# A change to a kernel

A Trainium2 kernel in raw Bass. Each change is traced through the code before it is run; then its result is given, and at the end why.

## The inputs

The reference program's inputs, by name, type and shape:

~~~text
x: float32 [4, 1024, 256]
ctx_768: float32 [4, 77, 192]
L0_attn_wq: float32 [256, 256]
L0_attn_wk: float32 [256, 256]
L0_attn_wv: float32 [256, 256]
L0_attn_wo: float32 [256, 256]
L0_xattn_Wq: float32 [256, 1024]
L0_xattn_Wk: float32 [192, 1024]
L0_xattn_Wv: float32 [192, 1024]
L0_xattn_Wo: float32 [1024, 256]
L0_xattn_bo: float32 [256]
L0_ffn_Wr: float32 [256, 8]
L0_ffn_br: float32 [8]
L0_ffn_W1: float32 [8, 256, 1024]
L0_ffn_b1: float32 [8, 1024]
L0_ffn_W2: float32 [8, 1024, 256]
L0_ffn_b2: float32 [8, 256]
~~~

## The kernel

This version passes the check below. Parts that the changes do not touch are left out, as marked.

~~~python
from contextlib import ExitStack
import concourse.bass as bass
from concourse import mybir
F32 = mybir.dt.float32
BF16 = mybir.dt.bfloat16
I32 = mybir.dt.int32
U32 = mybir.dt.uint32
ALU = mybir.AluOpType
ACT = mybir.ActivationFunctionType
AX = mybir.AxisListType.X
P = 128
EPS = 1e-5
NORM_MIN = 64.0
DENOM_MIN = 1e-6
def decoder_layer(nc, x, ctx_in, wq, wk, wv, wo, Wq, Wk, Wv, Wo, bo, Wr, br, W1, b1, W2, b2, out):
    B, N, C = x.shape
    H = 16
    D = C // H
    S = 32
    NK, CE = ctx_in.shape[1:]
    CEH = CE // 2
    INNER = Wq.shape[1]
    E, _, FF = W1.shape
    T = N // P
    CT = C // P
    G = H // 4
    QW = 512
    QH = N // QW
    QUADS = G * QH * T
    HP = H // 2
    FT = FF // P
    NKEY = H * NK
    PT = -(-NKEY // P)
    LAST = NKEY - (PT - 1) * P
    ctx = ExitStack()
    with ctx:
        def sb(name, shape, dt=F32):
            return ctx.enter_context(nc.sbuf_tensor(name, shape, dt))
        ident = sb("ident", [P, P])
        ident16 = sb("ident16", [P, P], BF16)
        wqkvT = sb("wqkvT", [P, CT, 3 * C])
        woT = sb("woT", [P, G, C])
# ... lines 43 to 46 left out
        den_pick = sb("den_pick", [P, P])
        x_raw = sb("x_raw", [P, T, C])
        x_res = sb("x_res", [P, T, C])
        x_hat = sb("x_hat", [P, T, C])
        xT = sb("xT", [P, CT, N])
# ... lines 52 to 58 left out
        NF, NS = D + 2, 6
        KR = NS * NF
# ... lines 61 to 68 left out
        rest = sb("rest", [P, 2, T * 4, NF])
        hT = arena_b[:, :].rearrange("p (f n) -> p f n", f=FT)
        oT = sb("oT", [P, G, N])
        qT = oT
        NBUF = 3
# ... lines 74 to 97 left out
        norms = sb("norms", [P, 2, G, T, 4])
        one_minus = sb("one_minus", [P, 2, G, T, 4])
        inv = sb("inv", [P, 2, G, T, 4])
        recip_den = x_hat[:, 0:QW // C, :].rearrange("p t c -> p (t c)")
        stats, meanvar, std, rstd = (sb(n, [P, 2, T, w]) for n, w in (("stats", 6), ("meanvar", 2), ("std", 1), ("rstd", 1)))
        norm_low = sb("norm_low", [P, 1])
        low1 = sb("low1", [1, 1])
# ... lines 105 to 115 left out
        n_dram = nc.dram_tensor("n_rows_dram", (B, NKEY, C), F32, kind="Internal").ap()
        m_dram = nc.dram_tensor("m_cols_dram", (B, C, NKEY), F32, kind="Internal").ap()
# ... lines 118 to 120 left out
        SETS = (("n", 0, 0), ("m", 0, 1), ("n", 1, 0), ("m", 1, 1), ("n", 2, 0), ("n", 3, 1))
        def stored_before(n, st):
            return sum(which == st for _, _, which in SETS[:n])
        PS = ctx.enter_context(nc.psum_tensor("PS", [P, 8, 512], F32))
        PER = dict(
            x_in=16, presets=4, f_stats=1, f_std=1, f_xhat=T, f_tr=T, f_xt=T,
            qk=T, v=T, squares=T, qk_out=T, norm=T, v_out=T,
            nlow=1, nlowT=1, flag=1, scaled=2,
            trq=2 * G, q_ready=2 * G, gmat=G, g_ready=G, f_split=4, f_tr6=8, f_op_ready=8,
            split=4 * (G - 1), tr6=8 * (G - 1), op_ready=8 * (G - 1),
            sc_act=QUADS, sc_dve=QUADS, squared=QUADS, z_out=QUADS, z_sq=QUADS, rooted=QUADS, pv=QUADS,
            acc_out=G * QH, den=G * QH, rden=2 * G * QH, o_ready=G * QH,
            x_res_free=1, oproj=T, o_res=T,
            stats=2, std=2, xhat=2 * T, tr=2 * T, xt=2 * T,
            mn_in=48, bo_added=1,
            xsc=T, xmax=T, shifted=T, xexp=T, xsum=T, xinv=T, xnorm=T, ptr=3 * T, pt_out=3 * T, xo=T, x_res=T,
            xs=1, rsc=1, route=1, w1_in=32, w2_in=32, b1_tr=1, b1_out=1, b2_added=1,
# ... lines 138 to 140 left out
        sem = {k: ctx.enter_context(nc.semaphore("s_" + k)) for k in PER}
        once = {k: ctx.enter_context(nc.semaphore("s_" + k)) for k in
                ("weights", "setup", "wtr", "wtr_out", "kvx", "kvx_out", "mn", "m_out", "n_out", "stored0", "stored1")}
        SETUP_STEPS = 13
        go, gone, stored = (ctx.enter_context(nc.semaphore("s_" + k)) for k in ("go", "gone", "stored"))
        hand = {k: ctx.enter_context(nc.semaphore("s_gen_" + k)) for k in
# ... lines 147 to 149 left out
        def after(eng, name, n):
            assert 0 < n <= PER[name]
            eng.wait_ge(sem[name], n)
        def all_batches(eng, batch):
            with eng.Fori(0, B - 1) as b:
                batch(b, b + 1)
            batch(B - 1, None)
        def batch_end(eng):
            eng.drain().then_inc(sem["batch_done"], 1)
            eng.wait_ge(go, 1)
            eng.sem_inc(gone, 1)
        def take(eng, name):
            eng.wait_ge(hand[name], 1)
            eng.sem_clear(hand[name])
        def every_key_tile(eng, body):
            with eng.Fori(0, QH) as qh:
                with eng.Fori(0, T) as kt:
                    for j in range(4):
                        body(qh, kt, j)
        def load_flag(eng):
            return eng.value_load(fast_flag[0:1, 0:1], min_val=0, max_val=1)
        SIDE = {f: [("qT", 2 * f - 12), ("qT", 2 * f - 11)] for f in range(6, 10)}
        SIDE.update({f: [("Gm", f - 10)] for f in range(10, 14)})
        N_WEIGHT_DMAS = 3 + CT * G + 1 + 2 + 1 + 3 + 1
# ... lines 174 to 204 left out
            def load_x(b):
                sp.dma_start(x_raw[:, :, :], x[bass.ds(b, 1)].rearrange("a (t p) c -> p (a t) c", p=P)
                             ).then_inc(sem["x_in"], 16)
            def all_meet():
                after(sp, "batch_done", 4)
                sp.sem_clear(range(first, last_sem + 1))
                sp.sem_inc(go, 1)
                sp.wait_ge(gone, 4)
                sp.sem_clear(go)
                sp.sem_clear(gone)
# ... lines 215 to 217 left out
                sp.sem_inc(sem["x_res_free"], 1)
# ... lines 219 to 247 left out
            def setup(ins):
                done[0] += 1
                ins.then_inc(once["setup"], 1)
                pool.wait_ge(once["setup"], done[0])
# ... lines 252 to 268 left out
            def front():
                flat = feat.rearrange("p w g t j s -> p (w g t j) s")
                half = flat.shape[1] // 2
                presets = ((flat[:, :, D + 3:S], 0.0), (flat[:, :, D + 2:D + 3], 1.0),
                           (flat[:, 0:half, D + 1:D + 2], 1.0), (flat[:, half:2 * half, D:D + 1], 2.0))
                for i, (places, value) in enumerate(presets):
                    pool.memset(places, value).then_inc(sem["presets"], 1)
                    after(pool, "presets", i + 1)
# ... lines 277 to 298 left out
        def _(act):
# ... lines 300 to 320 left out
            for n, (kind, i, st) in enumerate(SETS):
# ... lines 322 to 326 left out
                for k in range(H // 2):
                    at += 1
                    act.wait_ge(once["mn"], at)
                    heads = 4 * (k // 2) + k % 2
                    act.activation(n_stage[st][:, heads:heads + 3:2, :],
                                   PS[0:NK, 4 + k % 4, :].rearrange("p (h o) -> p h o", h=2), ACT.Copy
                                   ).then_inc(once["n_out"], 1)
            def layer_norm_std(i):
                after(act, "stats", i + 1)
                act.activation(std[:, 0, :, 0], meanvar[:, 0, :, 1], ACT.Sqrt, bias=EPS).then_inc(sem["std"], 1)
            def xT_out(i, t):
                after(act, "tr", i * T + t + 1)
                act.activation(xT[:, :, t * P:(t + 1) * P], PS[:, t % 2, 0:C].rearrange("p (c n) -> p c n", c=CT),
                               ACT.Copy).then_inc(sem["xt"], 1)
            def front_std():
                after(act, "f_stats", 1)
                act.activation(std[:, 1, :, 0], meanvar[:, 1, :, 1], ACT.Sqrt, bias=EPS).then_inc(sem["f_std"], 1)
            def front_transposed():
                for t in range(T):
                    after(act, "f_tr", t + 1)
                    act.activation(xT_next[:, :, t * P:(t + 1) * P], PS[:, t % 2, 0:C].rearrange("p (c n) -> p c n", c=CT),
                                   ACT.Copy).then_inc(sem["f_xt"], 1)
            def front_projected():
                for t in range(T):
                    after(act, "qk", t + 1)
                    if t >= 2:
                        after(act, "norm", t - 1)
                    src = PS[:, 2 + t % 2, :]
                    act.activation(sq[:, t % 2, :], src, ACT.Square).then_inc(sem["squares"], 1)
                    if t == 0:
                        after(act, "presets", 4)
                    act.activation(feat[:, 0, :, t, :, 0:D], src[:, 0:C].rearrange("p (g j d) -> p g j d", g=G, j=4), ACT.Copy)
                    act.activation(feat[:, 1, :, t, :, 0:D], src[:, C:2 * C].rearrange("p (g j d) -> p g j d", g=G, j=4),
                                   ACT.Copy, scale=-4.0).then_inc(sem["qk_out"], 1)
            def front_qT(f):
                g, half = f // 2, f % 2
                after(act, "trq", f + 1)
                act.activation(qT[:, g, half * 512:(half + 1) * 512], PS[:, 6 + f % 2, :], ACT.Copy
                               ).then_inc(sem["q_ready"], 1)
            def batch(b, nxt):
                def square(q):
                    after(act, "sc_act", q + 1)
                    if q >= NBUF:
                        after(act, "pv", q - NBUF + 1)
                    act.activation(root[:, q % NBUF, 0:2 * QW],
                                   PS[:, 2 * (q % 2):2 * (q % 2) + 2, :].rearrange("p j q -> p (j q)"),
                                   ACT.Square, bias=1.0).then_inc(sem["squared"], 1)
                def take_root(q):
                    after(act, "squared", q + 1)
                    after(act, "z_sq", q + 1)
                    act.activation(root[:, q % NBUF, :], root[:, q % NBUF, :], ACT.Sqrt, bias=-1.0
                                   ).then_inc(sem["rooted"], 1)
                def general_roots(qh, kt, j):
                    take(act, "u")
                    act.activation(g_root, g_u, ACT.Sqrt)
                    act.activation(g_root2, g_u, ACT.Sqrt, bias=2.0).then_inc(hand["roots"], 1)
                fast = load_flag(act)
                with act.If(fast == 1):
# ... lines 385 to 389 left out
                with act.Else():
                    for g in range(G):
                        every_key_tile(act, general_roots)
                layer_norm_std(0)
                for t in range(T):
                    xT_out(0, t)
                def p_out(t, i):
                    n = min(4, PT - 4 * i)
                    after(act, "ptr", 3 * t + i + 1)
                    act.activation(pT[:, t % 2, 4 * i:4 * i + n, :],
                                   PS[:, 4 + (3 * t + i) % 2, 0:n * P].rearrange("p (i q) -> p i q", i=n), ACT.Copy
                                   ).then_inc(sem["pt_out"], 1)
                for t in range(T + 1):
                    if t == T and nxt is not None:
# ... lines 404 to 411 left out
                        act.activation(prob[:, t % 3, :], prob[:, t % 3, :], ACT.Exp).then_inc(sem["xexp"], 1)
                if nxt is not None:
                    front_transposed()
                layer_norm_std(1)
                for t in range(T):
                    xT_out(1, t)
                if nxt is not None:
# ... lines 419 to 422 left out
                for f in range(2 * FT):
                    after(act, "h_prod", f + 1)
                    act.activation(hT[:, f // 2, (f % 2) * 512:(f % 2 + 1) * 512], PS[:, f % 4, :], ACT.Relu,
                                   bias=b1_sb[:, f // 2:f // 2 + 1]).then_inc(sem["h_out"], 1)
                    if nxt is not None:
                        for kind, i in SIDE.get(f, ()):
# ... lines 429 to 439 left out
        def _(dve):
            at = 0
            for n, (kind, i, st) in enumerate(SETS):
# ... lines 443 to 447 left out
                for k in range(H):
                    at += 1
                    dve.wait_ge(once["mn"], at)
                    dve.tensor_scalar(m_stage[:, :, k, :], PS[:, k % 4, 0:B * NK].rearrange("p (b k) -> p b k", b=B),
                                      float(INNER // H) ** -0.5, None, ALU.mult).then_inc(once["m_out"], 1)
            steps = [0]
            def step(ins):
                steps[0] += 1
                ins.then_inc(sem["dve_step"], 1)
                after(dve, "dve_step", steps[0])
            def tile_stats(src, t, of_next=0):
                return dve.bn_stats(stats[:, of_next, t, :], src[:, t, :])
            def layer_norm(src, names, i=0, of_next=0, x_hat_free=None):
                at_stats, at_std, at_xhat = names
                mv, r_std = meanvar[:, of_next], rstd[:, of_next]
                for t in range(T):
                    ins = dve.bn_aggr(mv[:, t, :], stats[:, of_next, t, :])
                    if t == T - 1:
                        ins.then_inc(sem[at_stats], 1)
                after(dve, at_std, i + 1)
                step(dve.reciprocal(r_std[:, :, 0], std[:, of_next, :, 0]))
                if x_hat_free:
                    after(dve, *x_hat_free)
                for t in range(T):
                    dve.tensor_scalar(x_hat[:, t, :], src[:, t, :], mv[:, t, 0:1], r_std[:, t, :],
                                      ALU.subtract, ALU.mult).then_inc(sem[at_xhat], 1)
            def front_stats(tiles):
                after(dve, "x_in", 16)
                for t in tiles:
                    ins = tile_stats(x_raw, t, of_next=1)
                    if t == T - 1:
                        step(ins)
            def front_norm(x_hat_free=None):
                layer_norm(x_raw, ("f_stats", "f_std", "f_xhat"), of_next=1, x_hat_free=x_hat_free)
            norms_flat, om_flat, inv_flat = (a[:, :, :, :, :].rearrange("p w g t j -> p (w g t j)")
# ... lines 483 to 515 left out
            def group(g):
                return feat[:, :, g, :, :, 0:NF].rearrange("p w t j s -> p w (t j) s")
            def high_q(g):
                f = group(g)[:, 0]
                dve.tensor_copy(parts[:, 0, :, 0:4:3, :], f[:, :, None, :].to_broadcast([P, T * 4, 2, NF])
                                ).then_inc(sem["dve_step"], 1)
                dve.tensor_copy(parts[:, 0, :, 5, :], f).then_inc(sem["dve_step"], 1)
                steps[0] += 2
            def high_k(g):
                f = group(g)[:, 1]
                step(dve.tensor_copy(parts[:, 1, :, 0:3, :], f[:, :, None, :].to_broadcast([P, T * 4, 3, NF])))
            def less_high(g):
                step(dve.tensor_tensor(rest[:, :, :, :], group(g), parts[:, :, :, 0, :], ALU.subtract))
            def middle(g):
                name, base = ("split", 4 * (g - 1)) if g else ("f_split", 0)
                dve.tensor_copy(parts[:, 0, :, 1:5:3, :], rest[:, 0, :, None, :].to_broadcast([P, T * 4, 2, NF])
                                ).then_inc(sem[name], 1)
                dve.tensor_copy(parts[:, 1, :, 3:5, :], rest[:, 1, :, None, :].to_broadcast([P, T * 4, 2, NF])
                                ).then_inc(sem[name], 1)
                after(dve, name, base + 2)
            def low(g):
                for w, m, l in ((0, 1, 2), (1, 3, 5)):
                    dve.tensor_tensor(parts[:, w, :, l, :], rest[:, w], parts[:, w, :, m, :], ALU.subtract
                                      ).then_inc(sem["split" if g else "f_split"], 1)
            def operand_out(g, e):
                turned, ready, base = ("tr6", "op_ready", 8 * (g - 1)) if g else ("f_tr6", "f_op_ready", 0)
                after(dve, turned, base + e + 1)
                dve.tensor_copy(opT[g % 2][0:KR, e // 4, e % 4, :], PS[0:KR, 7, :].bitcast(BF16)
                                ).then_inc(sem[ready], 1)
            def front_parts():
                high_q(0)
                high_k(0)
                less_high(0)
                middle(0)
                low(0)
                for g in range(G):
                    after(dve, "gmat", g + 1)
                    dve.tensor_tensor(Gm[:, g, :], PS[:, 6 + g % 2, 0:P], neg_block[:, :], ALU.mult
                                      ).then_inc(sem["g_ready"], 1)
            def batch(b, nxt):
                steps[0] = 0
                def acc_out(i):
                    g, qh = i // QH, i % QH
                    after(dve, "pv", T * (i + 1))
                    dve.tensor_copy(oT[:, g, qh * QW:(qh + 1) * QW], PS[:, 6, :]).then_inc(sem["acc_out"], 1)
                def recip(i, part):
                    if part == 0:
                        after(dve, "den", i + 1)
                        if i:
                            after(dve, "o_ready", i)
                    cols = slice(part * QW // 2, (part + 1) * QW // 2)
                    dve.reciprocal(recip_den[:, cols], PS[:, 7, cols]).then_inc(sem["rden"], 1)
                def normalise(i):
                    g, qh = i // QH, i % QH
                    after(dve, "rden", 2 * i + 2)
                    part = oT[:, g, qh * QW:(qh + 1) * QW]
                    dve.tensor_tensor(part, part, recip_den, ALU.mult).then_inc(sem["o_ready"], 1)
                def general_weights(g):
                    def body(qh, kt, j):
                        take(dve, "products")
                        dve.tensor_copy(g_k, one_minus[:, 1, g, bass.ds(kt, 1), j])
                        dve.tensor_copy(g_v, v_aug[:, bass.ds(kt, 1), 4 * g + j, :].rearrange("p a s -> p (a s)"))
                        dve.drain()
                        dve.tensor_scalar(g_denom, PS[:, 1, :], g_k, DENOM_MIN, ALU.mult, ALU.max)
                        dve.drain()
                        dve.reciprocal(g_over, g_denom)
                        dve.drain()
                        dve.scalar_tensor_tensor(g_u, PS[:, 0, :], 0.0, g_over, ALU.max, ALU.mult
                                                 ).then_inc(hand["u"], 1)
                        take(dve, "roots")
                        dve.tensor_tensor(g_root, g_root, g_root2, ALU.mult)
                        dve.drain()
                        dve.scalar_tensor_tensor(g_root, g_u, 1.0, g_root, ALU.add, ALU.add)
                        dve.drain()
                        dve.reciprocal(g_weight, g_root).then_inc(hand["weights"], 1)
                        take(dve, "sums")
                        rows = slice(j * S, (j + 1) * S)
                        total = g_sums[rows, g, bass.ds(qh * QW, QW)]
                        dve.tensor_tensor(total, PS[rows, 6, :], total, ALU.add).then_inc(hand["start"], 1)
                    return body
                steps_before = steps[0]
                fast = load_flag(dve)
                with dve.If(fast == 1):
                    for q in range(QUADS):
# ... lines 600 to 613 left out
                                recip(prev + 1, at - 3)
                            if at in (2, 5):
                                normalise(prev + (at == 5))
                        if g + 1 < G:
                            for when, make in ((2, high_q), (5, high_k), (6, less_high), (7, middle), (7, low)):
                                if at == when:
                                    make(g + 1)
                            if at >= 8:
                                operand_out(g + 1, at - 8)
                    for i in (G * QH - 2, G * QH - 1):
                        if i % 2:
                            acc_out(i)
                        recip(i, 0)
                        recip(i, 1)
                        normalise(i)
                with dve.Else():
                    steps_fast, steps[0] = steps[0], steps_before
                    columns = ident[:, :].rearrange("p (j s) -> p j s", j=4)
# ... lines 632 to 645 left out
                    dve.drain()
                    dve.tensor_copy(oT[:, :, :], g_sums)
                    dve.drain().then_inc(sem["acc_out"], G * QH)
                    for i in range(G * QH):
                        recip(i, 0)
                        recip(i, 1)
                        normalise(i)
                    assert steps[0] == steps_fast
                after(dve, "x_res_free", 1)
                for t in range(T):
                    after(dve, "oproj", t + 1)
                    dve.tensor_tensor(x_res[:, t, :], PS[:, 4 + t % 2, 0:C], x_raw[:, t, :], ALU.add
                                      ).then_inc(sem["o_res"], 1)
                    if t >= 1:
                        after(dve, "o_res", t)
                        tile_stats(x_res, t - 1)
                after(dve, "o_res", T)
                step(tile_stats(x_res, T - 1))
                layer_norm(x_res, ("stats", "std", "xhat"))
                def sc(t):
                    return PS[:, 0:4, 0:4 * NK].rearrange("p c (h k) -> p c h k", h=4)
                def x_sum(t):
                    after(dve, "xexp", t + 1)
                    pr = prob[:, t % 3, :].rearrange("p (h k) -> p h k", h=H)
                    dve.tensor_reduce(psumr[:, t % 2, :], pr, AX, ALU.add).then_inc(sem["xsum"], 1)
                    after(dve, "xsum", t + 1)
                    dve.reciprocal(pinv[:, t % 2, :], psumr[:, t % 2, :]).then_inc(sem["xinv"], 1)
                    after(dve, "xinv", t + 1)
                    dve.tensor_tensor(pr, pr, pinv[:, t % 2, :, None].to_broadcast([P, H, NK]), ALU.mult
                                      ).then_inc(sem["xnorm"], 1)
                def x_residual(t):
                    after(dve, "xo", t + 1)
                    if t == 0:
                        after(dve, "bo_added", 1)
                    dve.tensor_tensor(x_res[:, t, :], PS[:, 6 + t % 2, 0:C], x_res[:, t, :], ALU.add
                                      ).then_inc(sem["x_res"], 1)
                    after(dve, "x_res", t + 1)
                    return tile_stats(x_res, t)
# ... lines 684 to 700 left out
                    front_norm(("tr", T))
                x_residual(T - 2)
                step(x_residual(T - 1))
                layer_norm(x_res, ("stats", "std", "xhat"), i=1,
                           x_hat_free=("tr", T) if nxt is None else ("f_tr", T))
                after(dve, "xt", 2 * T)
                dve.tensor_reduce(xsum[:, :], xT[:, :, :], AX, ALU.add).then_inc(sem["xs"], 1)
                after(dve, "rsc", 1)
                step(dve.scalar_tensor_tensor(route_s[:, :], PS[0:1, 7, 0:E], 1.0 / N, br_sb[:, :], ALU.mult, ALU.add))
# ... lines 710 to 732 left out
        def _(pe):
# ... lines 734 to 796 left out
            def transpose_x(i, t):
                after(pe, "xhat", i * T + t + 1)
                if i * T + t >= 2:
                    after(pe, "xt", i * T + t - 1)
                for c in range(CT):
                    last = pe.transpose(PS[:, t % 2, c * P:(c + 1) * P], x_hat[:, t, c * P:(c + 1) * P], ident[:, :])
                last.then_inc(sem["tr"], 1)
            def front_transposes():
                for t in range(T):
                    after(pe, "f_xhat", t + 1)
                    if t >= 2:
                        after(pe, "f_xt", t - 1)
                    for c in range(CT):
                        last = pe.transpose(PS[:, t % 2, c * P:(c + 1) * P], x_hat[:, t, c * P:(c + 1) * P], ident[:, :])
                    last.then_inc(sem["f_tr"], 1)
            def front_project():
                for t in range(T):
                    after(pe, "f_xt", t + 1)
                    if t >= 2:
                        after(pe, "qk_out", t - 1)
                    for c in range(CT):
                        last = pe.matmul(PS[:, 2 + t % 2, :], xT_next[:, c, t * P:(t + 1) * P], wqkvT[:, c, 0:2 * C],
                                         start=(c == 0), stop=(c == CT - 1))
                    last.then_inc(sem["qk"], 1)
                    if t >= 2:
                        after(pe, "v_out", t - 1)
                    for c in range(CT):
                        last = pe.matmul(PS[:, 4 + t % 2, 0:C], xT_next[:, c, t * P:(t + 1) * P], wqkvT[:, c, 2 * C:3 * C],
                                         start=(c == 0), stop=(c == CT - 1))
                    last.then_inc(sem["v"], 1)
                after(pe, "nlow", 1)
                pe.transpose(PS[0:1, 6, 0:P], norm_low[:, :], ident[:, :]).then_inc(sem["nlowT"], 1)
            def front_turn_q(f):
                g, half = f // 2, f % 2
                if f == 0:
                    after(pe, "qk_out", T)
                    after(pe, "scaled", 1)
                    after(pe, "flag", 1)
                if f >= 2:
                    after(pe, "q_ready", f - 1)
                for i in range(T // 2):
                    last = pe.transpose(PS[:, 6 + f % 2, i * P:(i + 1) * P],
                                        feat[:, 0, g, half * T // 2 + i].rearrange("p j s -> p (j s)"), ident[:, :])
                last.then_inc(sem["trq"], 1)
            def front_gmat(g):
                if g == 0:
                    after(pe, "v_out", T)
                    after(pe, "scaled", 2)
                after(pe, "q_ready", 2 * G - 1 + g % 2) if g < 2 else after(pe, "g_ready", g - 1)
                for t in range(T):
                    last = pe.matmul(PS[:, 6 + g % 2, 0:P],
                                     feat[:, 1, g, t].rearrange("p j s -> p (j s)"),
                                     v_aug[:, t, 4 * g:4 * g + 4, :].rearrange("p h s -> p (h s)"),
                                     start=(t == 0), stop=(t == T - 1))
                last.then_inc(sem["gmat"], 1)
            def turn_operand(g, e, general=False):
                split, turned, ready, n = ("split", "tr6", "op_ready", g - 1) if g else ("f_split", "f_tr6", "f_op_ready", 0)
                if e == 0:
                    after(pe, split, 4 * n + 4)
                if n or e:
                    after(pe, ready, 8 * n + e)
                if g == 0 and e == 0:
                    after(pe, "g_ready", G)
                if n and e == 0 and not general:
                    after(pe, "rden", 4 * n)
                for t in range(T):
                    last = pe.transpose(PS[0:KR, 7, :].bitcast(BF16)[:, t * P:(t + 1) * P],
                                        parts[:, e // 4, 4 * t + e % 4].rearrange("p s f -> p (s f)"), ident16[:, :])
                last.then_inc(sem[turned], 1)
            def batch(b, nxt):
# ... lines 867 to 895 left out
                def denominators(i):
                    g, qh = i // QH, i % QH
                    after(pe, "acc_out", i + 1)
                    if i:
                        after(pe, "rden", 2 * i)
                    after(pe, "op_ready", 8 * min(G - 1, i // QH + 1))
                    pe.matmul(PS[:, 7, :], den_pick[:, :], oT[:, g, qh * QW:(qh + 1) * QW],
                              start=True, stop=True).then_inc(sem["den"], 1)
                def general_products(g):
                    def body(qh, kt, j):
                        take(pe, "start")
                        pe.matmul(PS[:, 0, :], opT[g % 2][0:KR, 1, j, bass.ds(kt * P, P)],
                                  opT[g % 2][0:KR, 0, j, bass.ds(qh * QW, QW)], start=True, stop=True)
                        pe.matmul(PS[:, 1, :], one_minus_q[:, j, :], qT[:, g, bass.ds(qh * QW, QW)],
                                  start=True, stop=True).then_inc(hand["products"], 1)
                        take(pe, "weights")
                        pe.matmul(PS[j * S:(j + 1) * S, 6, :], g_v, g_weight, start=True, stop=True
                                  ).then_inc(hand["sums"], 1)
                    return body
                fast = load_flag(pe)
                with pe.If(fast == 1):
# ... lines 917 to 923 left out
                            denominators(gq * QH - 2 + (at == 3))
                        if gq + 1 < G and at >= 8:
                            turn_operand(gq + 1, at - 8)
                    denominators(G * QH - 2)
                    denominators(G * QH - 1)
                    after(pe, "squared", QUADS)
                    after(pe, "z_out", QUADS)
                with pe.Else():
# ... lines 932 to 935 left out
                            after(pe, "op_ready", 8 * g)
                        every_key_tile(pe, general_products(g))
                    take(pe, "start")
                    for i in range(G * QH):
                        denominators(i)
                after(pe, "o_ready", G * QH)
                for t in range(T):
                    if t >= 2:
                        after(pe, "o_res", t - 1)
                    for g in range(G):
                        last = pe.matmul(PS[:, 4 + t % 2, 0:C], oT[:, g, t * P:(t + 1) * P], woT[:, g, :],
                                         start=(g == 0), stop=(g == G - 1))
                    last.then_inc(sem["oproj"], 1)
                for t in range(T):
                    transpose_x(0, t)
                after(pe, "xt", T)
                def x_scores(t):
                    if t >= 1:
                        after(pe, "shifted", t)
                    for i in range(4):
                        for c in range(CT):
                            last = pe.matmul(PS[:, i, 0:4 * NK], xT[:, c, t * P:(t + 1) * P],
                                             Mb[:, c, 4 * i * NK:4 * (i + 1) * NK],
                                             start=(c == 0), stop=(c == CT - 1))
                    last.then_inc(sem["xsc"], 1)
                def x_turn(t):
                    after(pe, "xnorm", t + 1)
                    for i in range(3):
                        if 3 * t + i >= 2:
                            after(pe, "pt_out", 3 * t + i - 1)
                        for k in range(4 * i, min(4 * i + 4, PT)):
                            n = P if k < PT - 1 else LAST
                            last = pe.transpose(PS[0:n, 4 + (3 * t + i) % 2, (k % 4) * P:(k % 4 + 1) * P],
                                                prob[:, t % 3, k * P:k * P + n], ident[:, :])
                        last.then_inc(sem["ptr"], 1)
                def x_weigh(t):
                    if t == 0:
                        after(pe, "mn_in", 48)
                    after(pe, "pt_out", 3 * t + 3)
                    if t >= 2:
                        after(pe, "x_res", t - 1)
                    for k in range(PT):
                        n = P if k < PT - 1 else LAST
                        last = pe.matmul(PS[:, 6 + t % 2, 0:C], pT[0:n, t % 2, k, :], Nb[0:n, k, :],
                                         start=(k == 0), stop=(k == PT - 1))
                    last.then_inc(sem["xo"], 1)
                after(pe, "o_res", T)
                after(pe, "mn_in", 48)
                after(pe, "o_ready", G * QH)
                for t in range(T + 2):
                    if t < T:
                        x_scores(t)
                    if 1 <= t <= T:
                        x_turn(t - 1)
                    if t >= 2:
                        x_weigh(t - 2)
                after(pe, "shifted", T)
                if nxt is not None:
                    front_transposes()
                    after(pe, "f_xt", T)
                for t in range(T):
                    transpose_x(1, t)
                after(pe, "xs", 1)
                for c in range(CT):
                    last = pe.matmul(PS[0:1, 7, 0:E], xsum[:, c:c + 1], Wr_sb[:, c, :],
                                     start=(c == 0), stop=(c == CT - 1))
                last.then_inc(sem["rsc"], 1)
                after(pe, "pt_out", 3 * T)
                if nxt is not None:
                    front_project()
                    after(pe, "flag", 1)
                after(pe, "xt", 2 * T)
                after(pe, "w1_in", PER["w1_in"])
                pe.transpose(PS[:, 6, 0:FT], b1_rows[:, :], ident[0:FT, 0:FT]).then_inc(sem["b1_tr"], 1)
                if nxt is not None:
                    after(pe, "qk_out", T)
# ... lines 1012 to 1035 left out
                    last.then_inc(sem["y"], 1)
                batch_end(pe)
            front_transposes()
            front_project()
            for f in range(2 * G):
                front_turn_q(f)
            for g in range(G):
# ... lines 1043 to 1047 left out
_INS = ['x', 'ctx_768', 'L0_attn_wq', 'L0_attn_wk', 'L0_attn_wv', 'L0_attn_wo', 'L0_xattn_Wq', 'L0_xattn_Wk',
        'L0_xattn_Wv', 'L0_xattn_Wo', 'L0_xattn_bo', 'L0_ffn_Wr', 'L0_ffn_br', 'L0_ffn_W1', 'L0_ffn_b1',
        'L0_ffn_W2', 'L0_ffn_b2']
_OUTS = [((4, 1024, 256), 'float32')]
def kernel(**inputs):
# ... lines 1053 to 1058 left out
    for name in _INS:
        a = _np.ascontiguousarray(inputs[name])
        arrays[f"in_{name}_dram"] = a
        args.append(nc.dram_tensor(f"in_{name}_dram", a.shape, _mybir.dt.from_np(a.dtype), kind="ExternalInput").ap())
    for i, (shape, dtype) in enumerate(_OUTS):
        dt = _mybir.dt.from_np(_np.dtype(dtype))
        args.append(nc.dram_tensor(f"out_{i}_dram", shape, dt, kind="ExternalOutput").ap())
# ... lines 1066 to 1069 left out
~~~

## The check

Each version is built for the chip and then run in the instruction-level simulator with its race detector on. The run must end, and the outputs must be finite and agree with the reference within bounds. A version can fail by a data race, a semaphore race, a deadlock, NaN or inf, wrong values, a read of memory that it has not written, or a refusal by the build. The simulator fills memory that was never written with NaN and refuses most reads of bytes that still belong to an earlier tile.

## Change 1, to the kernel above

~~~diff
--- before.py
+++ after.py
@@ -98,7 +98,7 @@
         norms = sb("norms", [P, 2, G, T, 4])
         one_minus = sb("one_minus", [P, 2, G, T, 4])
         inv = sb("inv", [P, 2, G, T, 4])
-        recip_den = x_hat[:, 0:QW // C, :].rearrange("p t c -> p (t c)")
+        recip_den = rest[:, :, :, :].rearrange("p w x f -> p (w x f)")[:, 0:QW]
         stats, meanvar, std, rstd = (sb(n, [P, 2, T, w]) for n, w in (("stats", 6), ("meanvar", 2), ("std", 1), ("rstd", 1)))
         norm_low = sb("norm_low", [P, 1])
         low1 = sb("low1", [1, 1])
@@ -122,6 +122,15 @@
         def stored_before(n, st):
             return sum(which == st for _, _, which in SETS[:n])
         PS = ctx.enter_context(nc.psum_tensor("PS", [P, 8, 512], F32))
+        LAST_SUMS = G * QH - 1
+        TH = T // 2
+        def den_bank(i):
+            return 4 if i == LAST_SUMS else 7
+        def o_bank(t):
+            bank, col = (7, t % 2 * C) if t < TH else (5 + t % 2 * 2, 0)
+            return PS[:, bank, col:col + C]
+        def tr_bank(i, t):
+            return PS[:, t % 2 + (6 if i == 0 and t >= TH else 0), 0:C]
         PER = dict(
             x_in=16, presets=4, f_stats=1, f_std=1, f_xhat=T, f_tr=T, f_xt=T,
             qk=T, v=T, squares=T, qk_out=T, norm=T, v_out=T,
@@ -129,9 +138,9 @@
             trq=2 * G, q_ready=2 * G, gmat=G, g_ready=G, f_split=4, f_tr6=8, f_op_ready=8,
             split=4 * (G - 1), tr6=8 * (G - 1), op_ready=8 * (G - 1),
             sc_act=QUADS, sc_dve=QUADS, squared=QUADS, z_out=QUADS, z_sq=QUADS, rooted=QUADS, pv=QUADS,
-            acc_out=G * QH, den=G * QH, rden=2 * G * QH, o_ready=G * QH,
+            acc_out=G * QH, den=G * QH, rden=2 * LAST_SUMS + 4, o_ready=LAST_SUMS + 4,
             x_res_free=1, oproj=T, o_res=T,
-            stats=2, std=2, xhat=2 * T, tr=2 * T, xt=2 * T,
+            stats=3, std=3, xhat=2 * T, tr=2 * T, xt=2 * T,
             mn_in=48, bo_added=1,
             xsc=T, xmax=T, shifted=T, xexp=T, xsum=T, xinv=T, xnorm=T, ptr=3 * T, pt_out=3 * T, xo=T, x_res=T,
             xs=1, rsc=1, route=1, w1_in=32, w2_in=32, b1_tr=1, b1_out=1, b2_added=1,
@@ -331,12 +340,12 @@
                     act.activation(n_stage[st][:, heads:heads + 3:2, :],
                                    PS[0:NK, 4 + k % 4, :].rearrange("p (h o) -> p h o", h=2), ACT.Copy
                                    ).then_inc(once["n_out"], 1)
-            def layer_norm_std(i):
+            def layer_norm_std(i, tiles):
                 after(act, "stats", i + 1)
-                act.activation(std[:, 0, :, 0], meanvar[:, 0, :, 1], ACT.Sqrt, bias=EPS).then_inc(sem["std"], 1)
+                act.activation(std[:, 0, tiles, 0], meanvar[:, 0, tiles, 1], ACT.Sqrt, bias=EPS).then_inc(sem["std"], 1)
             def xT_out(i, t):
                 after(act, "tr", i * T + t + 1)
-                act.activation(xT[:, :, t * P:(t + 1) * P], PS[:, t % 2, 0:C].rearrange("p (c n) -> p c n", c=CT),
+                act.activation(xT[:, :, t * P:(t + 1) * P], tr_bank(i, t).rearrange("p (c n) -> p c n", c=CT),
                                ACT.Copy).then_inc(sem["xt"], 1)
             def front_std():
                 after(act, "f_stats", 1)
@@ -390,9 +399,10 @@
                 with act.Else():
                     for g in range(G):
                         every_key_tile(act, general_roots)
-                layer_norm_std(0)
-                for t in range(T):
-                    xT_out(0, t)
+                for half in range(2):
+                    layer_norm_std(half, slice(half * TH, (half + 1) * TH))
+                    for t in range(half * TH, (half + 1) * TH):
+                        xT_out(0, t)
                 def p_out(t, i):
                     n = min(4, PT - 4 * i)
                     after(act, "ptr", 3 * t + i + 1)
@@ -412,7 +422,7 @@
                         act.activation(prob[:, t % 3, :], prob[:, t % 3, :], ACT.Exp).then_inc(sem["xexp"], 1)
                 if nxt is not None:
                     front_transposed()
-                layer_norm_std(1)
+                layer_norm_std(2, slice(0, T))
                 for t in range(T):
                     xT_out(1, t)
                 if nxt is not None:
@@ -457,18 +467,21 @@
                 after(dve, "dve_step", steps[0])
             def tile_stats(src, t, of_next=0):
                 return dve.bn_stats(stats[:, of_next, t, :], src[:, t, :])
-            def layer_norm(src, names, i=0, of_next=0, x_hat_free=None):
-                at_stats, at_std, at_xhat = names
+            def layer_norm(src, names, i=0, of_next=0, x_hat_free=None, t0=0, t1=T):
+                norm_aggregate(names[0], of_next, t0, t1)
+                norm_apply(src, names[1:], i, of_next, x_hat_free, t0, t1)
+            def norm_aggregate(at_stats, of_next, t0, t1):
+                for t in range(t0, t1):
+                    ins = dve.bn_aggr(meanvar[:, of_next, t, :], stats[:, of_next, t, :])
+                ins.then_inc(sem[at_stats], 1)
+            def norm_apply(src, names, i, of_next, x_hat_free, t0, t1):
+                at_std, at_xhat = names
                 mv, r_std = meanvar[:, of_next], rstd[:, of_next]
-                for t in range(T):
-                    ins = dve.bn_aggr(mv[:, t, :], stats[:, of_next, t, :])
-                    if t == T - 1:
-                        ins.then_inc(sem[at_stats], 1)
                 after(dve, at_std, i + 1)
-                step(dve.reciprocal(r_std[:, :, 0], std[:, of_next, :, 0]))
+                step(dve.reciprocal(r_std[:, t0:t1, 0], std[:, of_next, t0:t1, 0]))
                 if x_hat_free:
                     after(dve, *x_hat_free)
-                for t in range(T):
+                for t in range(t0, t1):
                     dve.tensor_scalar(x_hat[:, t, :], src[:, t, :], mv[:, t, 0:1], r_std[:, t, :],
                                       ALU.subtract, ALU.mult).then_inc(sem[at_xhat], 1)
             def front_stats(tiles):
@@ -559,17 +572,30 @@
                     after(dve, "pv", T * (i + 1))
                     dve.tensor_copy(oT[:, g, qh * QW:(qh + 1) * QW], PS[:, 6, :]).then_inc(sem["acc_out"], 1)
                 def recip(i, part):
+                    parts_of = 4 if i == LAST_SUMS else 2
                     if part == 0:
                         after(dve, "den", i + 1)
                         if i:
                             after(dve, "o_ready", i)
-                    cols = slice(part * QW // 2, (part + 1) * QW // 2)
-                    dve.reciprocal(recip_den[:, cols], PS[:, 7, cols]).then_inc(sem["rden"], 1)
-                def normalise(i):
+                    cols = slice(part * QW // parts_of, (part + 1) * QW // parts_of)
+                    dve.reciprocal(recip_den[:, cols], PS[:, den_bank(i), cols]).then_inc(sem["rden"], 1)
+                def normalise(i, quarter=None):
                     g, qh = i // QH, i % QH
-                    after(dve, "rden", 2 * i + 2)
-                    part = oT[:, g, qh * QW:(qh + 1) * QW]
-                    dve.tensor_tensor(part, part, recip_den, ALU.mult).then_inc(sem["o_ready"], 1)
+                    n = QW if quarter is None else QW // 4
+                    at = (quarter or 0) * n
+                    after(dve, "rden", 2 * i + (2 if quarter is None else quarter + 1))
+                    part = oT[:, g, qh * QW + at:qh * QW + at + n]
+                    dve.tensor_tensor(part, part, recip_den[:, at:at + n], ALU.mult).then_inc(sem["o_ready"], 1)
+                def o_residual(t):
+                    if t == 0:
+                        after(dve, "x_res_free", 1)
+                    after(dve, "oproj", t + 1)
+                    dve.tensor_tensor(x_res[:, t, :], o_bank(t), x_raw[:, t, :], ALU.add
+                                      ).then_inc(sem["o_res"], 1)
+                    after(dve, "o_res", t + 1)
+                    ins = tile_stats(x_res, t)
+                    if t in (TH - 1, T - 1):
+                        step(ins)
                 def general_weights(g):
                     def body(qh, kt, j):
                         take(dve, "products")
@@ -614,18 +640,22 @@
                                 recip(prev + 1, at - 3)
                             if at in (2, 5):
                                 normalise(prev + (at == 5))
+                        if g == G - 1:
+                            if at in (11, 12):
+                                recip(LAST_SUMS - 1, at - 11)
+                            if at == 13:
+                                normalise(LAST_SUMS - 1)
+                            if at >= 14:
+                                o_residual(at - 14)
                         if g + 1 < G:
                             for when, make in ((2, high_q), (5, high_k), (6, less_high), (7, middle), (7, low)):
                                 if at == when:
                                     make(g + 1)
                             if at >= 8:
                                 operand_out(g + 1, at - 8)
-                    for i in (G * QH - 2, G * QH - 1):
-                        if i % 2:
-                            acc_out(i)
-                        recip(i, 0)
-                        recip(i, 1)
-                        normalise(i)
+                    o_residual(2)
+                    o_residual(3)
+                    acc_out(LAST_SUMS)
                 with dve.Else():
                     steps_fast, steps[0] = steps[0], steps_before
                     columns = ident[:, :].rearrange("p (j s) -> p j s", j=4)
@@ -646,22 +676,22 @@
                     dve.drain()
                     dve.tensor_copy(oT[:, :, :], g_sums)
                     dve.drain().then_inc(sem["acc_out"], G * QH)
-                    for i in range(G * QH):
+                    for i in range(LAST_SUMS):
                         recip(i, 0)
                         recip(i, 1)
                         normalise(i)
+                    for t in range(TH):
+                        o_residual(t)
                     assert steps[0] == steps_fast
-                after(dve, "x_res_free", 1)
-                for t in range(T):
-                    after(dve, "oproj", t + 1)
-                    dve.tensor_tensor(x_res[:, t, :], PS[:, 4 + t % 2, 0:C], x_raw[:, t, :], ALU.add
-                                      ).then_inc(sem["o_res"], 1)
-                    if t >= 1:
-                        after(dve, "o_res", t)
-                        tile_stats(x_res, t - 1)
-                after(dve, "o_res", T)
-                step(tile_stats(x_res, T - 1))
-                layer_norm(x_res, ("stats", "std", "xhat"))
+                norm_aggregate("stats", 0, 0, TH)
+                for quarter in range(4):
+                    recip(LAST_SUMS, quarter)
+                    normalise(LAST_SUMS, quarter)
+                    if quarter == 1:
+                        norm_apply(x_res, ("std", "xhat"), 0, 0, None, 0, TH)
+                for t in range(TH, T):
+                    o_residual(t)
+                layer_norm(x_res, ("stats", "std", "xhat"), i=1, t0=TH)
                 def sc(t):
                     return PS[:, 0:4, 0:4 * NK].rearrange("p c (h k) -> p c h k", h=4)
                 def x_sum(t):
@@ -701,7 +731,7 @@
                     front_norm(("tr", T))
                 x_residual(T - 2)
                 step(x_residual(T - 1))
-                layer_norm(x_res, ("stats", "std", "xhat"), i=1,
+                layer_norm(x_res, ("stats", "std", "xhat"), i=2,
                            x_hat_free=("tr", T) if nxt is None else ("f_tr", T))
                 after(dve, "xt", 2 * T)
                 dve.tensor_reduce(xsum[:, :], xT[:, :, :], AX, ALU.add).then_inc(sem["xs"], 1)
@@ -799,7 +829,7 @@
                 if i * T + t >= 2:
                     after(pe, "xt", i * T + t - 1)
                 for c in range(CT):
-                    last = pe.transpose(PS[:, t % 2, c * P:(c + 1) * P], x_hat[:, t, c * P:(c + 1) * P], ident[:, :])
+                    last = pe.transpose(tr_bank(i, t)[:, c * P:(c + 1) * P], x_hat[:, t, c * P:(c + 1) * P], ident[:, :])
                 last.then_inc(sem["tr"], 1)
             def front_transposes():
                 for t in range(T):
@@ -809,8 +839,8 @@
                     for c in range(CT):
                         last = pe.transpose(PS[:, t % 2, c * P:(c + 1) * P], x_hat[:, t, c * P:(c + 1) * P], ident[:, :])
                     last.then_inc(sem["f_tr"], 1)
-            def front_project():
-                for t in range(T):
+            def front_project(tiles):
+                for t in tiles:
                     after(pe, "f_xt", t + 1)
                     if t >= 2:
                         after(pe, "qk_out", t - 1)
@@ -824,6 +854,7 @@
                         last = pe.matmul(PS[:, 4 + t % 2, 0:C], xT_next[:, c, t * P:(t + 1) * P], wqkvT[:, c, 2 * C:3 * C],
                                          start=(c == 0), stop=(c == CT - 1))
                     last.then_inc(sem["v"], 1)
+            def front_least_norm():
                 after(pe, "nlow", 1)
                 pe.transpose(PS[0:1, 6, 0:P], norm_low[:, :], ident[:, :]).then_inc(sem["nlowT"], 1)
             def front_turn_q(f):
@@ -899,8 +930,16 @@
                     if i:
                         after(pe, "rden", 2 * i)
                     after(pe, "op_ready", 8 * min(G - 1, i // QH + 1))
-                    pe.matmul(PS[:, 7, :], den_pick[:, :], oT[:, g, qh * QW:(qh + 1) * QW],
+                    pe.matmul(PS[:, den_bank(i), :], den_pick[:, :], oT[:, g, qh * QW:(qh + 1) * QW],
                               start=True, stop=True).then_inc(sem["den"], 1)
+                def o_project(t):
+                    after(pe, "o_ready", LAST_SUMS + (t - TH + 1 if t >= TH else 0))
+                    if t >= 2:
+                        after(pe, "o_res", t - 1)
+                    for g in range(G):
+                        last = pe.matmul(o_bank(t), oT[:, g, t * P:(t + 1) * P], woT[:, g, :],
+                                         start=(g == 0), stop=(g == G - 1))
+                    last.then_inc(sem["oproj"], 1)
                 def general_products(g):
                     def body(qh, kt, j):
                         take(pe, "start")
@@ -924,8 +963,10 @@
                             denominators(gq * QH - 2 + (at == 3))
                         if gq + 1 < G and at >= 8:
                             turn_operand(gq + 1, at - 8)
-                    denominators(G * QH - 2)
-                    denominators(G * QH - 1)
+                        if q == QUADS - 6:
+                            denominators(LAST_SUMS - 1)
+                        if q >= QUADS - 2:
+                            o_project(q - (QUADS - 2))
                     after(pe, "squared", QUADS)
                     after(pe, "z_out", QUADS)
                 with pe.Else():
@@ -936,19 +977,17 @@
                             after(pe, "op_ready", 8 * g)
                         every_key_tile(pe, general_products(g))
                     take(pe, "start")
-                    for i in range(G * QH):
+                    for i in range(LAST_SUMS):
                         denominators(i)
-                after(pe, "o_ready", G * QH)
-                for t in range(T):
-                    if t >= 2:
-                        after(pe, "o_res", t - 1)
-                    for g in range(G):
-                        last = pe.matmul(PS[:, 4 + t % 2, 0:C], oT[:, g, t * P:(t + 1) * P], woT[:, g, :],
-                                         start=(g == 0), stop=(g == G - 1))
-                    last.then_inc(sem["oproj"], 1)
-                for t in range(T):
+                    for t in range(TH):
+                        o_project(t)
+                denominators(LAST_SUMS)
+                o_project(TH)
+                o_project(TH + 1)
+                for t in range(TH):
                     transpose_x(0, t)
-                after(pe, "xt", T)
+                for t in range(TH + 2, T):
+                    o_project(t)
                 def x_scores(t):
                     if t >= 1:
                         after(pe, "shifted", t)
@@ -979,19 +1018,24 @@
                         last = pe.matmul(PS[:, 6 + t % 2, 0:C], pT[0:n, t % 2, k, :], Nb[0:n, k, :],
                                          start=(k == 0), stop=(k == PT - 1))
                     last.then_inc(sem["xo"], 1)
-                after(pe, "o_res", T)
+                after(pe, "xt", TH)
                 after(pe, "mn_in", 48)
-                after(pe, "o_ready", G * QH)
                 for t in range(T + 2):
                     if t < T:
                         x_scores(t)
+                    if t == 0:
+                        for rest_t in range(TH, T):
+                            transpose_x(0, rest_t)
+                        after(pe, "xt", T)
                     if 1 <= t <= T:
                         x_turn(t - 1)
                     if t >= 2:
                         x_weigh(t - 2)
                 after(pe, "shifted", T)
+                after(pe, "pt_out", 3 * T)
                 if nxt is not None:
                     front_transposes()
+                    front_project(range(2))
                     after(pe, "f_xt", T)
                 for t in range(T):
                     transpose_x(1, t)
@@ -1000,9 +1044,9 @@
                     last = pe.matmul(PS[0:1, 7, 0:E], xsum[:, c:c + 1], Wr_sb[:, c, :],
                                      start=(c == 0), stop=(c == CT - 1))
                 last.then_inc(sem["rsc"], 1)
-                after(pe, "pt_out", 3 * T)
                 if nxt is not None:
-                    front_project()
+                    front_project(range(2, T))
+                    front_least_norm()
                     after(pe, "flag", 1)
                 after(pe, "xt", 2 * T)
                 after(pe, "w1_in", PER["w1_in"])
@@ -1036,7 +1080,8 @@
                     last.then_inc(sem["y"], 1)
                 batch_end(pe)
             front_transposes()
-            front_project()
+            front_project(range(T))
+            front_least_norm()
             for f in range(2 * G):
                 front_turn_q(f)
             for g in range(G):
~~~

### Trace

1. The hunks, in diff order.
   - `recip_den` moves from `x_hat` to the flattened `rest`.
   - `LAST_SUMS`, `TH`, `den_bank`, `o_bank` and `tr_bank` are new (banks 0, 1, 4, 5, 6, 7).
   - `PER` changes for rden, o_ready, stats and std.
   - ACT: `layer_norm_std` takes a tile range, and `xT_out` reads `tr_bank`.
   - DVE: `layer_norm` is split in two, `recip` and `normalise` take quarters, and `o_residual` is new. The fast loop takes sums 6 and residuals 0 and 1; the tail is redone; the last norm uses i=2.
   - PE: `transpose_x` writes `tr_bank`, and `front_project` takes tiles. `denominators` uses `den_bank`, and `o_project` is new. The fast loop, the tail, the x loop and the front order change.

2. Constants: T=8, C=256, G=4, QH=2, QW=512, QUADS=64, LAST_SUMS=7, TH=4. `rest` is [P,2,32,18], which is 1152 floats, so 512 fit. It is allocated before `recip_den`. No SBUF allocation grows.

3. Does `recip_den` collide with the split work in `rest`? In a group, `normalise(prev + (at == 5))` is the last reader, at `at`=5. `less_high` writes `rest` at `at`=6, and `low` reads it at `at`=7. All of these are on DVE, a strict FIFO. `step` in `high_k` follows `normalise` at `at`=5 and waits for a later completion. The next `recip` waits on `den`, which PE raises after `op_ready`, hence after the `split` increments of `low`. In group 3 no `less_high` runs, so `recip(6)` at `at`=11 and 12 has `rest` to itself. Closed.

4. Counts. The last sums run `recip(7, 0..3)`, taking rden from 14 to 18; PER is 2·7+4=18. `normalise(7, quarter)` waits for rden 15, 16, 17 and 18. o_ready goes from 7 to 11, and PER is 11. `o_project(4)` waits for 8 and `o_project(7)` for 11. Quarter 0 normalises `oT[:, 3, 512:640]`, exactly tile 4. Tiles 0 to 3 need the even sums 0, 2, 4 and 6, which o_ready 7 covers. stats and std reach 3. Closed.

5. Steps: `o_residual(3)` adds one `step` in both branches before `assert steps[0] == steps_fast`, and the split norm adds another. The bound for dve_step lies in left-out lines 138 to 140, so whether the `assert` in `after` holds is not shown.

6. Does the PE tail deadlock? `denominators(7)` waits for acc_out 8. DVE runs `acc_out(LAST_SUMS)` after `o_residual(3)`, which waits for oproj 4. PE must therefore issue projections 0 to 3 first. In the general branch `for t in range(TH): o_project(t)` does so. In the fast branch `q >= QUADS - 2` gives tiles 0 and 1 at q=62 and 63, and tiles 2 and 3 only if the loop runs to 65. That loop header is in lines 917 to 923, left out. The rest of the tail is acyclic: `recip(7,0)` needs den 8, `norm_apply` needs std 1 after stats 1, and `o_project(6)` needs o_ready 10 and o_res 5, all earlier on DVE.

7. New banks in the tail. `den_bank(7)` is bank 4, written after `after(pe, "z_out", QUADS)`. Tile 4 uses bank 5, tile 5 bank 7, tile 6 bank 5 and tile 7 bank 7. `o_project(5)` waits for o_res 4, so every earlier read of bank 7 is finished. `o_project(6)` waits for o_res 5, so bank 5 is read out. Each reader of tiles 4 to 7 is in the other bank from the next write. Closed.

8. `o_project` for tiles 0 to 3: `bank, col = (7, t % 2 * C) if t < TH`. Tile 0 is bank 7 columns 0 to 255, tile 1 is bank 7 columns 256 to 511, and tiles 2 and 3 repeat these. The question is what separates PE's write of tile t+1 from DVE's read of tile t.
   - Tile 0: `last.then_inc(sem["oproj"], 1)` makes oproj 1. DVE then passes `after(dve, "oproj", t + 1)` and runs `tensor_tensor(x_res[:, t, :], o_bank(t), ...)` on bank 7.
   - Tile 1 waits for `o_ready` 7 only, already true; `if t >= 2` skips the o_res wait. PE writes bank 7 with no wait on that read.
   - Tile 2 waits for o_res 1, the read of tile 0. DVE's read of tile 1 starts at oproj 2 and ends in o_res 2, which PE does not await. Tile 3 waits for o_res 2 while tile 2 may be being read.

   The columns differ, so no float is overwritten early. The bank and all four quadrants are the same.

9. Could the fast loop order them anyway? Any wait sits inside the left-out `scores` or `weigh`. In the general branch nothing does: the four `o_project` calls are adjacent, and DVE's four `o_residual` calls follow `normalise(6)`. The emitted code contains both branches, and a run takes one per flag. For tile 3 in the fast branch, a weigh on quad 63 could wait for z_sq of quad 63, but `o_residual(2)` comes after the whole DVE loop. Such a wait would not order that read before PE's write.

10. What the hardware makes of it: the Trainium skill's PSUM page says a TensorE write and a VectorE access to the same bank and quadrant raise a collision even at disjoint columns, with reads coming back wrong. The former lines alternated banks 4 and 5 with `t % 2`, so a wait on o_res t−1 sufficed. The same wait with one bank is one tile short.

11. Accumulation bits: `start=(g == 0)` for tile 1 clears bank 7's bits, but tile 0's group has already completed on PE in order. Values are unaffected.

12. Transposes. `tr_bank(0, 4)` is bank 6 and `tr_bank(0, 5)` bank 7. xhat 5 comes after `o_residual(7)`, so bank 7 is read out; bank 6 was copied by `acc_out(7)`. t=6 waits for xt 5, freeing bank 6. `x_scores(0)` takes banks 0 to 3 after `after(pe, "xt", TH)`, so ACT has read banks 0 and 1. `after(pe, "xt", T)` precedes `x_turn(0)` and `x_weigh(0)`. Closed.

13. The early `front_project(range(2))` writes banks 2 to 5. `after(pe, "shifted", T)` releases 0 to 3 and `after(pe, "pt_out", 3 * T)`, moved up, releases 4 and 5. Both precede it, and ACT emits all its `p_out` before `front_transposed`. `front_least_norm` still follows tile 7. Closed.

14. Weighing: values, counts and the moved `recip_den` hold. The fault met first is bank 7, written by PE for one projection tile while DVE may read the previous tile, with no semaphore between. It is printed for tiles 1 to 3 and comes early in the tail of the first batch. The forecast is an unordered PSUM bank conflict. What could still let it pass is a detector that orders by bytes alone, since the columns are disjoint.

Verdict before the run: it fails with a data race (chance of passing: 37 in 100).

### Result

The version failed with a data race.

~~~text
PsumBankConflict: PSUM bank conflict (core 0): DVE READ(PS) and the earlier PE WRITE(PS) both use PSUM bank 7, partitions 0-31, and nothing orders them: the earlier instruction is PE instruction #1068 and engine DVE is only synchronized with PE instructions through #1056.
Prior Instruction I-6798 :  PE Matmult out=[dt.float32@PS_set+3840:[[4096, 128], [1, 256]]] in=[dt.float32@woT_set+768:[[1024, 128], [1, 256]], dt.float32@oT_set+3200:[[4096, 128], [1, 128]]] start_tensor_calc=False stop_tensor_calc=True tile_size=(128, 128) tile_position=(0, 0)  update:S[s_oproj]++1
Current Instruction I-2711 : DVE TensorTensor wait:S[s_oproj]>=1 out=[dt.float32@x_res_set:[[2048, 128], [1, 256]]] in=[dt.float32@PS_set+3584:[[4096, 128], [1, 256]], dt.float32@x_raw_set:[[2048, 128], [1, 256]]] op=AluOpType.add  update:S[s_o_res]++1
~~~

## Trying a fix

Step 8 found this: DVE's `o_residual(0)` reads bank 7 from PS+3584 at `s_oproj>=1`, while PE #1068 writes tile 1 at PS+3840, beyond the #1056 that DVE awaited. Tiles 1 to 3 need a wait for `o_res` t; later tiles alternate banks and keep t−1.

~~~diff
--- before.py
+++ after.py
@@ -935,6 +935,6 @@
                 def o_project(t):
                     after(pe, "o_ready", LAST_SUMS + (t - TH + 1 if t >= TH else 0))
-                    if t >= 2:
-                        after(pe, "o_res", t - 1)
+                    if t >= 1:
+                        after(pe, "o_res", t if t < TH else t - 1)
                     for g in range(G):
                         last = pe.matmul(o_bank(t), oT[:, g, t * P:(t + 1) * P], woT[:, g, :],
~~~

Each of tiles 1 to 3 now starts after DVE has read the previous tile out of bank 7, in both branches. The new risk is a deadlock, but `o_residual(t - 1)` needs only the projection already issued and earlier work, and DVE reaches it before `acc_out(LAST_SUMS)`. All counts stay within `o_res=T`. What remains is a second fault, hidden so far, in the rearranged tail or in left-out lines that use the changed counts. Chance of passing: 80 in 100.

The patched version passed the check.

The run confirms that the two lines cure the fault and that no second one showed; the patched version was not run on a chip. What it gives up is the overlap of projections 1 to 3 with the residual read of the tile before, which one bank does not allow. Tiles 4 to 7 keep their wait. The run bears out only the branch that the input took, and the general branch rests on the code. That DVE reaches the awaited residuals in the fast branch without needing later PE work rests on the left-out lines of the two loops.

## Why change 1 failed

The rule that decides the case is in the Trainium skill's PSUM page: two engines conflict by bank and 32-partition quadrant, disjoint columns included. Before the change, `PS[:, 4 + t % 2, 0:C]` protected these lines: with alternating banks, a wait on the read two tiles back was enough. By the same PSUM page, an overlap on a chip raises `PSUM_COLLISION` and can corrupt the read; not run.

The trace in hindsight. The forecast was right, and step 8 decided it.

Step 6 left a true but open condition: "tiles 2 and 3 only if the loop runs to 65". Whether it is met rests on the left-out loop header. The printed `o_project(q - (QUADS - 2))` under `q >= QUADS - 2` does need q=64 and 65 for tiles 2 and 3. The patched version leaves that line alone and ends, which settles the deadlock doubt only if the input takes the fast branch.

Step 5's doubt about the dve_step bound is settled, since the build went through. Step 9 left room for waits in the left-out `scores` and `weigh`; if the fast branch ran, the message shows that none ordered tile 1, and in the general branch no such wait stands between the tiles. Step 14 places the fault "early in the tail", but in the fast branch tile 1 is projected inside the loop, at q=63.

To carry over. When a change moves alternating PSUM outputs of TensorE into one bank, recheck how many reader completions each write waits for: a wait one tile behind needs the neighbouring tiles in different banks or different 32-partition quadrants, and separate columns of one bank do not replace that.
